# A change to a kernel

A Trainium2 kernel in raw Bass. Each change is traced through the code before it is run; then its result is given, and at the end why.

## The inputs

The reference program's inputs, by name, type and shape:

~~~text
x: float32 [1, 128, 128]
ctx_1024: float32 [1, 2048, 128]
mask_Bx1x1xS2_if1: int32 [1, 1, 1, 2048]
L0_xattn_w_sim: float32 [384]
L0_xattn_b_sim: float32 [1]
L0_xattn_W_qv: float32 [512, 128]
L0_xattn_b_qv: float32 [128]
L0_attn_Wq: float32 [128, 128]
L0_attn_bq: float32 [128]
L0_attn_Wk: float32 [128, 128]
L0_attn_bk: float32 [128]
L0_attn_Wv: float32 [128, 128]
L0_attn_bv: float32 [128]
L0_attn_Wo: float32 [128, 128]
L0_attn_bo: float32 [128]
L0_ffn_q_w: float32 [128, 128]
L0_ffn_q_b: float32 [128]
L0_ffn_k_w: float32 [128, 64]
L0_ffn_k_b: float32 [64]
L0_ffn_v_w: float32 [128, 64]
L0_ffn_v_b: float32 [64]
L0_ffn_o_w: float32 [128, 128]
L0_ffn_o_b: float32 [128]
L0_ffn_router_w: float32 [128, 8]
L0_ffn_router_b: float32 [8]
L0_ffn_w1: float32 [8, 128, 256]
L0_ffn_b1: float32 [8, 256]
L0_ffn_w2: float32 [8, 256, 128]
L0_ffn_b2: float32 [8, 128]
L1_xattn_Wq: float32 [128, 128]
L1_xattn_bq: float32 [128]
L1_xattn_Wk: float32 [128, 128]
L1_xattn_bk: float32 [128]
L1_xattn_Wv: float32 [128, 128]
L1_xattn_bv: float32 [128]
L1_xattn_Wo: float32 [128, 128]
L1_xattn_bo: float32 [128]
L1_attn_qkv_weight: float32 [384, 128]
L1_attn_proj_weight: float32 [128, 128]
L1_attn_proj_bias: float32 [128]
L1_ffn_q_nw: float32 [255, 128]
L1_ffn_q_nb: float32 [255]
L1_ffn_q_w1: float32 [256, 128, 16]
L1_ffn_q_b1: float32 [256, 16]
L1_ffn_q_w2: float32 [256, 16, 128]
L1_ffn_q_b2: float32 [256, 128]
L1_ffn_k_nw: float32 [255, 128]
L1_ffn_k_nb: float32 [255]
L1_ffn_k_w1: float32 [256, 128, 16]
L1_ffn_k_b1: float32 [256, 16]
L1_ffn_k_w2: float32 [256, 16, 128]
L1_ffn_k_b2: float32 [256, 128]
L1_ffn_v_nw: float32 [255, 128]
L1_ffn_v_nb: float32 [255]
L1_ffn_v_w1: float32 [256, 128, 16]
L1_ffn_v_b1: float32 [256, 16]
L1_ffn_v_w2: float32 [256, 16, 128]
L1_ffn_v_b2: float32 [256, 128]
L1_ffn_f_nw: float32 [255, 128]
L1_ffn_f_nb: float32 [255]
L1_ffn_f_w1: float32 [256, 128, 16]
L1_ffn_f_b1: float32 [256, 16]
L1_ffn_f_w2: float32 [256, 16, 128]
L1_ffn_f_b2: float32 [256, 128]
L2_xattn_W_q: float32 [128, 128]
L2_xattn_W_k: float32 [128, 128]
L2_xattn_W_v: float32 [128, 128]
L2_xattn_W_o: float32 [128, 128]
L2_xattn_b_o: float32 [128]
L2_attn_Wqkv: float32 [384, 128]
L2_attn_Wout: float32 [128, 128]
L2_attn_Wpos: float32 [16, 4]
L2_attn_coeffs: float32 [4, 101]
L2_ffn_ln1_scale: float32 [128]
L2_ffn_ln1_bias: float32 [128]
L2_ffn_w_qkv: float32 [128, 384]
L2_ffn_b_qkv: float32 [384]
L2_ffn_w_attnproj: float32 [128, 128]
L2_ffn_b_attnproj: float32 [128]
L2_ffn_ln2_scale: float32 [128]
L2_ffn_ln2_bias: float32 [128]
L2_ffn_w_gate: float32 [128, 8]
L2_ffn_b_gate: float32 [8]
L2_ffn_w_fc: float32 [8, 128, 512]
L2_ffn_b_fc: float32 [8, 512]
L2_ffn_w_fcproj: float32 [8, 512, 128]
L2_ffn_b_fcproj: float32 [8, 128]
L3_xattn_w_kv: float32 [128, 2048]
L3_xattn_w_q: float32 [128, 1024]
L3_xattn_w_out1: float32 [1024, 128]
L3_xattn_w_out2: float32 [128, 128]
L3_xattn_gamma: float32 [128]
L3_attn_Wq: float32 [128, 128]
L3_attn_Wk: float32 [128, 128]
L3_attn_Wv: float32 [128, 128]
L3_attn_Wm1: float32 [32, 128]
L3_attn_bm1: float32 [32]
L3_attn_Wm2: float32 [16, 32]
L3_attn_bm2: float32 [16]
L3_attn_Wproj: float32 [128, 128]
L3_attn_Wfc: float32 [512, 128]
L3_attn_Wcp: float32 [128, 512]
L3_ffn_conf_w: float32 [8, 128]
L3_ffn_conf_b: float32 [8]
L3_ffn_gate_w: float32 [8, 512, 128]
L3_ffn_up_w: float32 [8, 512, 128]
L3_ffn_down_w: float32 [8, 128, 512]
L3_ffn_wealth: float32 [8]
~~~

## The kernel

This version passes the check below. Parts that the changes do not touch are left out, as marked.

~~~python
from contextlib import ExitStack
import numpy as np
import concourse.bass as bass
from concourse import mybir
F32 = mybir.dt.float32
BF16 = mybir.dt.bfloat16
F32R = mybir.dt.float32r
I32 = mybir.dt.int32
ALU = mybir.AluOpType
ACT = mybir.ActivationFunctionType
AX = mybir.AxisListType
P = 128
CTX = 2048
KT_N = CTX // P
BANK = 512
NB = CTX // BANK
H = 16
E = 8
# ... lines 19 to 26 left out
HIDDEN = -2.0 ** 99
PAIRS = H // 2
PW = 18
# ... lines 30 to 36 stand in the diff
         ("hm4", H), ("bm8", P), ("bm4", P), ("before", E * E), ("gather", 15 * 16),
         ("flip", P), ("hm32", 4), ("hm32m", 4), ("strip", 2 * P - 8),
# ... lines 39 to 66 left out
        self.sem, self.order, self.value, self.taken = sem, [], {}, 0
    def plan(self, *names):
        for n in names:
            assert n not in self.value, n
            self.order.append(n)
            self.value[n] = len(self.order)
    def at(self, name):
        return self.value[name]
    def now(self, name):
        assert self.order[self.taken] == name, (self.order[self.taken], name)
        self.taken += 1
        return 1
def build(nc, dram, out, scratch):
    ctx = ExitStack()
    with ctx:
        def sb(name, shape, dt=F32):
            return ctx.enter_context(nc.sbuf_tensor(name, shape, dt))
        def sem(name):
            return ctx.enter_context(nc.semaphore(name))
        ps = ctx.enter_context(nc.psum_tensor("banks", [P, 8, BANK], F32))
        tiles = {n: sb("p_" + n, [P, width(PACKS[n])]) for n in ("first", "const", "cols", "w_a")}
        rows_t = sb("p_rows", [P, width(ROWS)])
        REG = 8192
# ... lines 90 to 92 left out
        keysT = sb("keysT", [P, CTX])
        values_at = -(-nc.sbuf_base // 32) * 32
        values_t = sb("values", [P, KT_N * VW + 16])
        probs = sb("probs", [P, 2, CTX])
# ... lines 97 to 101 left out
        xnT = sb("xnT", [P, P])
# ... lines 103 to 111 left out
        half = sb("half", [P, 2])
        one = sb("one", [P, P])
# ... lines 114 to 121 left out
        seen = sb("seen", [P, 4])
        nmax = sb("nmax", [P, H])
        wsum = sb("wsum", [P, NB, H])
        vaug = sb("vaug", [P, H * 9 + 32])
# ... lines 126 to 135 stand in the diff
        nbias = shared[:, 8 * P:8 * P + 4 * NODES]
        U = ps[:, 6, :]
        at = {}
# ... lines 139 to 159 left out
        sbq = sb("sbq", [P, CTX])
        def over(name, shape, offset):
            return nc.alloc_sbuf_tensor_at(name, shape, F32R, offset=offset)
        keys_r = {"l1x": over("keys_l1x", [P, 4, CTX], region_at + 4 * REG),
                  "l2x": over("keys_l2x", [P, 4, CTX], region_at + 8 * REG)}
        query_r = over("query_r", [P, CTX], sbq_at)
# ... lines 166 to 174 left out
        ident = at["ident"]
        T, V, A, G = (Steps(sem(n)) for n in ("tensor_steps", "vector_steps", "scalar_steps", "gpsimd_steps"))
        PS, PU, PV, PX = (Steps(sem(n)) for n in ("peak_scores", "turned_scores", "weighed_units", "turned_shifts"))
        VM, VL, VQ, VO = (Steps(sem(n)) for n in ("peaks_found", "quad_peaks", "shifts_placed", "quads_taken"))
        GX, AP_ = (Steps(sem(n)) for n in ("shifts_split", "units_weighted"))
        v_link, a_link, g_link = sem("vector_link"), sem("scalar_link"), sem("gpsimd_link")
# ... lines 181 to 187 stand in the diff
        linked = {"v": 0, "a": 0, "g": 0}
# ... lines 189 to 196 left out
        def gl(pool, ins):
            linked["g"] += 1
            ins.then_inc(g_link, 1)
            pool.wait_ge(g_link, linked["g"])
# ... lines 201 to 206 left out
        def mm(o, lhsT, rhs, start=True, stop=True):
            return nc.tensor.matmul(o, lhsT, rhs, start=start, stop=stop)
        def tr(o, i, n=P):
            return nc.tensor.transpose(o, i, ident[0:n, 0:n])
        def bc(ap, axis, shape):
            return ap.unsqueeze(axis).broadcast_to(shape)
# ... lines 213 to 232 stand in the diff
            load("first", tiles["first"][:, :], dram["first"])
            load("mask", keysT[96:97, :].bitcast(I32), dram["mask"])
            load("cols", tiles["cols"][:, :], dram["cols"])
            load("ctxT", ctxT[:, :], dram["ctxT"])
            load("rows", rows_t[:, :], dram["rows"].partition_broadcast(P))
# ... lines 238 to 249 stand in the diff
            load("w_b", region[:, w_b_at:w_b_at + width(W_B)], dram["w_b"])
            load("w_c", region[:, w_b_at + width(W_B):2 * REG], dram["w_c"])
            sp.wait_ge(T.sem, T.at(("o", "k")))
            stack_keys(sp, "l2x", wide_high)
            sp.wait_ge(T.sem, T.at(("o", "f")))
            load("w_l2f", region[:, 0:REG], dram["w_l2f"])
            sp.wait_ge(bias_out, 16)
            sp.wait_ge(V.sem, V.at("l1f.x"))
            hankel = bass.AP(scratch.tensor, 0, [[1, P], [255, H], [1, P]])
            load("bias", biases.rearrange("p (h t) -> p h t", h=H), hankel)
            sp.wait_ge(V.sem, V.at("l2x.o"))
            load("ctx2", values[:, :, 0:P], dram["ctx"])
            load("l2f_b2", b2rows, dram["l2f_b2"].partition_broadcast(P))
            sp.wait_ge(T.sem, T.at(("l3x", "pv", H // 2 - 1, 3)))
            load("w_l3f", region[:, 0:REG], dram["w_l3f"])
            sp.wait_ge(T.sem, T.at(("l3x", "w", H - 1)))
# ... lines 266 to 272 left out
        def norm_vector(dve, tag, src, eps=EPS):
# ... lines 274 to 285 left out
        def turn_tensor(pe, tag, src, ready, bank=7, n=P):
            pe.wait_ge(V.sem, V.at(ready))
            tr(ps[0:n, bank, 0:P], src, P).then_inc(T.sem, T.now(tag + ".turned"))
        def turn_vector(dve, tag, dst, bank=7, n=P):
# ... lines 290 to 305 left out
        SCALAR_TURNS = 2
# ... lines 307 to 334 left out
        def evacuated(eng, tag, g, c):
            steps = A if c < SCALAR_TURNS else V
            eng.wait_ge(steps.sem, steps.at((tag, "e", g, c)))
        def ctx_tensor(pe, tag, nh, score, weigh_tile, last=None):
            def scores(h, *quarters):
                if h == nh:
                    return
                for b in quarters:
                    n = NB * h + b - RING
                    if n >= 0:
                        pe.wait_ge(A.sem, A.at((tag, "x", n // NB, n % NB)))
                    score(h, b).then_inc(T.sem, T.now((tag, "s", h, b)))
# ... lines 347 to 354 left out
            def weigh(g, c):
                evacuated(pe, tag, g, c)
                for j in range(4):
                    m = weigh_tile(g, 4 * c + j, probsT[:, c, j * P:(j + 1) * P])
                m.then_inc(T.sem, T.now((tag, "pv", g, c)))
# ... lines 360 to 385 left out
        def ctx_vector(dve, tag, nh, scale, between=None):
# ... lines 387 to 506 left out
            vl(dve, nc.vector.tensor_tensor(small2[:, :], small2[:, :], at["before"], ALU.mult))
# ... lines 508 to 520 left out
        def moe_tensor(pe, tag, w_in, w_gate, w_out, xT, per, midway=None):
# ... lines 522 to 548 left out
        def moe_scalar(act, tag, func, bias):
            for g in range(tag_groups[tag]):
# ... lines 551 to 556 left out
                else:
                    if g >= 2:
                        act.wait_ge(T.sem, T.at((tag, "o", g - 2)))
                    for j in range(4):
                        m = nc.scalar.activation(probs[:, 1, o + j * P:o + (j + 1) * P], ps[:, g % 2, j * P:(j + 1) * P],
                                                 func, bias=bias[:, 4 * g + j:4 * g + j + 1])
# ... lines 563 to 583 left out
        def hidden_vector(dve, g):
            z = shared[96:97, :]
            vl(dve, nc.vector.tensor_reduce(seen[96:97, 0:1], z, AX.X, ALU.min))
# ... lines 587 to 594 stand in the diff
            vl(dve, nc.vector.tensor_tensor_reduce(tC[:, :], xn[:, :], at["w1"], 1.0, 0.0, ALU.mult, ALU.add,
                                                   small4[:, 0:1]))
        ramped, steps = probs[0:4, 0, 0:64], probs[0:64, 0, 64:64 + H]
        def distance_tensor(pe, i):
# ... lines 599 to 605 left out
            else:
                mm(ps[0:H, 7, 128:128 + 255], steps, at["dist"][0:64, :]).then_inc(T.sem, T.now("d.3"))
        def distance_vector(dve, i):
            dve.wait_ge(T.sem, T.at(f"d.{i}"))
            o, src = ((ramped, ps[0:4, 5, 256:320]), (steps, ps[0:64, 6, 256:256 + H]),
                      (dists[:, :], ps[0:H, 7, 128:128 + 255]))[i - 1]
            nc.vector.tensor_copy(o, src).then_inc(V.sem, V.now(f"d.{i}"))
        def l0x():
# ... lines 614 to 667 left out
            def _(dve):
# ... lines 669 to 678 left out
                nc.vector.tensor_tensor(s[:, 2:3], s[:, 1:2], nmax[:, 0:1],
                                        ALU.subtract).then_inc(V.sem, V.now("l0x.t"))
                dve.wait_ge(T.sem, T.at("l0x.row"))
                nc.vector.tensor_reduce(s[0:1, 4:5], ps[0:1, 0, 0:P], AX.X, ALU.max,
                                        negate=True).then_inc(V.sem, V.now("l0x.rowmax"))
                dve.wait_ge(A.sem, A.at("l0x.rowexp"))
                vl(dve, nc.vector.reciprocal(s[0:1, 6:7], s[0:1, 5:6]))
                nc.vector.tensor_scalar(tC[0:1, :], tC[0:1, :], s[0:1, 6:7], None,
                                        ALU.mult).then_inc(V.sem, V.now("l0x.row"))
# ... lines 688 to 702 left out
            @on("act")
# ... lines 704 to 711 stand in the diff
                                     accum_out=s[0:1, 5:6]).then_inc(A.sem, A.now("l0x.rowexp"))
            @on("pool")
            def _(pool):
                norm_gpsimd(pool, tag)
                loaded(pool, "first")
                loaded(pool, "const")
                nc.gpsimd.tensor_copy(identb[:, :], ident)
                nc.gpsimd.tensor_copy(causalb[:, :], at["causal"]).then_inc(G.sem, G.now("prelude"))
# ... lines 720 to 726 stand in the diff
                    nc.gpsimd.tensor_copy(quad_rows[:, 112 + 16 * i:128 + 16 * i], tmp18[:, 18 * i:18 * i + 16])
                    nc.gpsimd.tensor_copy(quad_sums[:, 112 + 16 * i:128 + 16 * i].rearrange("p (i c) -> p i c", c=8),
# ... lines 729 to 742 stand in the diff
            start_plan(tag)
            T.plan("d.2", "l0a.qkv", "mask.any", "d.3")
            V.plan("d.2", ("l1x", "low", 0), "l0a.v", "mask", "l0a.q", "l0a.k", "d.3")
            T.plan(("l1x", "kp", 2))
            turn_plan("l0a.q")
            V.plan(("l1x", "low", 1))
            T.plan("l0a.kv", ("l1x", "kp", 3))
# ... lines 750 to 756 stand in the diff
            def _(pe):
                for b in (0, 1):
                    keys_tensor(pe, "l1x", at["w_l1x_k"], b, 2 + b)
# ... lines 760 to 762 left out
# ... lines 763 to 768 stand in the diff
                keys_tensor(pe, "l1x", at["w_l1x_k"], 2, 2)
# ... lines 770 to 772 left out
                pe.wait_ge(V.sem, V.at(("l1x", "low", 1)))
                keys_tensor(pe, "l1x", at["w_l1x_k"], 3, 3)
# ... lines 775 to 789 left out
            def _(dve):
                dve.wait_ge(V.sem, V.at("l0x.x"))
# ... lines 792 to 804 stand in the diff
# ... lines 805 to 816 left out
            def _(act):
# ... lines 818 to 823 stand in the diff
# ... lines 824 to 850 left out
                values_tensor(pe, "l1x", at["w_l1x_v"], (0, 1, 2, 3), (None,) * 4)
                pe.wait_ge(V.sem, V.at("l0f.qkv"))
                pe.wait_ge(A.sem, A.at(("l1x", "v", 3)))
# ... lines 854 to 912 left out
        def mix_vector(dve, tag, comb, base, biases=True):
# ... lines 914 to 918 left out
            src = base
            for e in range(E):
                last = e == E - 1
# ... lines 922 to 928 left out
                src = dst
# ... lines 930 to 939 left out
        def keys_vector(dve, tag, bias, b, bank, high):
# ... lines 941 to 946 left out
            m.then_inc(V.sem, V.now((tag, "low", b)))
# ... lines 948 to 950 left out
        def values_tensor(pe, tag, wv, banks, after):
            for b in range(4):
                if after[b] is not None:
                    pe.wait_ge(V.sem, V.at((tag, "low", after[b])))
# ... lines 955 to 958 left out
        def values_scalar(act, tag, banks):
            for b in range(4):
                act.wait_ge(T.sem, T.at((tag, "vp", b)))
                o = values_t[:, 4 * b * VW:4 * (b + 1) * VW].rearrange("p (u w) -> p u w", w=PW)
                nc.scalar.copy(o[:, :, 0:16], ps[:, banks[b], :].rearrange("p (u w) -> p u w", w=16)).then_inc(
                    A.sem, A.now((tag, "v", b)))
        def shift_gpsimd(pool, tag, q):
            s = q % 2
# ... lines 967 to 1003 stand in the diff
                if masked:
# ... lines 1005 to 1055 stand in the diff
                    return mm(ps[:, 1, 0:P], quad_sums[:, 112 - 32 * q:240 - 32 * q], taken_quad(q), q == 0,
                              q == QUADS - 1)
                for k in range(9):
# ... lines 1059 to 1081 stand in the diff
                mm(ps[:, 3, 0:P], tB[:, :], w("o")).then_inc(T.sem, T.now(tag + ".y"))
                keep(4, 6)
# ... lines 1084 to 1138 stand in the diff
                m = nc.vector.tensor_tensor(tB[:, :], ps[:, 0, 0:P], tC[:, :], ALU.mult)
# ... lines 1140 to 1142 left out
                m.then_inc(V.sem, V.now(tag + ".o"))
# ... lines 1144 to 1173 stand in the diff
            tag = "l1a"
# ... lines 1175 to 1185 left out
            def _(pe):
# ... lines 1187 to 1193 left out
                mm(ps[:, 2, 0:P], xnT[:, :], w[:, 2 * P:3 * P]).then_inc(T.sem, T.now("l1a.qkv"))
# ... lines 1195 to 1197 left out
                mm(ps[:, 4, 0:P], tB[:, :], one[:, :]).then_inc(T.sem, T.now("l1a.kv"))
# ... lines 1199 to 1296 left out
        def walk_vector(dve, first, count, name, place=0):
# ... lines 1298 to 1325 left out
        def l1f():
# ... lines 1327 to 1348 left out
            V.plan("l1f.y")
# ... lines 1350 to 1355 stand in the diff
            @on("pe")
            def _(pe):
# ... lines 1358 to 1367 left out
                    keys_tensor(pe, "l2x", at["w_b.l2x_k"], b, 3 + b)
                values_tensor(pe, "l2x", at["w_b.l2x_v"], (7, 3, 4, 5), (None, 0, 1, 2))
                pe.wait_ge(A.sem, A.at(("l2x", "v", 3)))
# ... lines 1371 to 1380 left out
                mm(logits(0), xnT[:, :], nodew[:, 3 * NODES:4 * NODES]).then_inc(T.sem, T.now("l1f.nodef"))
# ... lines 1382 to 1427 left out
            def _(act):
# ... lines 1429 to 1432 left out
                    tree_scalar(act, n)
# ... lines 1434 to 1439 stand in the diff
                norm_gpsimd(pool, "l1f")
                pool.wait_ge(V.sem, V.at("l1f.sd"))
                nc.gpsimd.tensor_tensor(mv[:, 3:4], mv[:, 2:3], half[:, 1:2], ALU.pow).then_inc(G.sem, G.now("l1f.sd"))
                pool.wait_ge(V.sem, V.at("l1f.xx"))
                nc.gpsimd.tensor_tensor(mv[:, 3:4], mv[:, 2:3], half[:, 0:1], ALU.pow).then_inc(G.sem, G.now("l1f.xx"))
# ... lines 1445 to 1726 left out
                def score(h, b):
                    hi, lo = query_r[:, h * P:(h + 1) * P], query_lo[:, h * P:(h + 1) * P]
                    c = slice(b * BANK, (b + 1) * BANK)
                    mm(ps[:, b, :], hi, ctx_hi[:, c], True, False)
                    mm(ps[:, b, :], hi, ctx_lo[:, c], False, False)
                    return mm(ps[:, b, :], lo, ctx_hi[:, c], False, True)
                def scores(h, half):
                    if h:
                        pe.wait_ge(A.sem, A.at((tag, "x", h - 1, half)))
                    for b in (2 * half, 2 * half + 1):
                        m = score(h, b)
                    m.then_inc(T.sem, T.now((tag, "s", h, half)))
# ... lines 1739 to 1746 left out
                def weigh(p, cs):
                    if p == 0 and 0 in cs:
                        pe.wait_ge(V.sem, V.at(("l3x.qlo", 1)))
                    if p >= 2 and 0 in cs:
                        pe.wait_ge(V.sem, V.at((tag, "a", 2 * p - 3)))
                    o = ps[:, 6 + p % 2, 0:2 * P]
                    for c in cs:
                        pe.wait_ge(V.sem, V.at((tag, "e", 2 * p + 1, c)))
                        for t in range(4 * c, 4 * c + 4):
                            hi, lo = (of[:, t, :, :].rearrange("p a b -> p (a b)") for of in (weights_hi, weights_lo))
                            rhi, rlo = rows_hi[:, t * P:(t + 1) * P], rows_lo[:, t * P:(t + 1) * P]
                            mm(o, rhi, hi, t == 0, False)
                            mm(o, rhi, lo, False, False)
                            m = mm(o, rlo, hi, False, t == KT_N - 1)
                        m.then_inc(T.sem, T.now((tag, "pv", p, c)))
# ... lines 1762 to 1897 left out
        def l3a():
# ... lines 1899 to 2011 left out
            def _(act):
                act.wait_ge(T.sem, T.at("l3a.z"))
                act.wait_ge(V.sem, V.at("l3a.nb"))
                nc.scalar.activation(tB[0:H, :], ps[0:H, 7, 0:P], ACT.Exp, bias=s[0:H, 0:1],
                                     scale=-1.0).then_inc(A.sem, A.now("l3a.z"))
# ... lines 2017 to 2026 left out
        def l3f():
# ... lines 2028 to 2048 left out
            def _(dve):
# ... lines 2050 to 2057 left out
                nc.vector.tensor_reduce(s[:, 40:41], s[:, 16:24], AX.X, ALU.max, negate=True).then_inc(V.sem, V.now("l3f.bm"))
# ... lines 2059 to 2072 left out
            def _(act):
                act.wait_ge(V.sem, V.at("l3f.conf"))
                nc.scalar.activation(s[:, 8:16], s[:, 0:8], ACT.Exp, scale=-1.0).then_inc(A.sem, A.now("l3f.conf"))
                act.wait_ge(V.sem, V.at("l3f.bm"))
                nc.scalar.activation(s[:, 0:8], s[:, 16:24], ACT.Exp, bias=s[:, 40:41]).then_inc(A.sem, A.now("l3f.w"))
# ... lines 2078 to 2082 left out
        tmp18 = sb("halves", [P, 36])
# ... lines 2084 to 2089 stand in the diff
        l0x()
# ... lines 2091 to 2104 left out
        def _(sp):
            sp.wait_ge(V.sem, V.at("l3f.x"))
            nc.sync.dma_start(out, xs[:, 1 - x_at["l3f"], :]).then_inc(stored, 16)
            sp.wait_ge(stored, 16)
# ... lines 2109 to 2145 left out
    c["before"] = np.tile((e[None, :] < e[:, None]).reshape(1, E * E), (P, 1))
# ... lines 2147 to 2164 left out
def packed(inputs):
# ... lines 2166 to 2176 left out
        return np.ascontiguousarray(np.concatenate(got, axis=1))
# ... lines 2178 to 2181 left out
        return np.concatenate([m, np.zeros_like(m)], axis=2).reshape(-1, P)
# ... lines 2183 to 2242 left out
~~~

## The check

Each version is built for the chip and then run in the instruction-level simulator with its race detector on. The run must end, and the outputs must be finite and agree with the reference within bounds. A version can fail by a data race, a semaphore race, a deadlock, NaN or inf, wrong values, a read of memory that it has not written, or a refusal by the build. The simulator fills memory that was never written with NaN and refuses most reads of bytes that still belong to an earlier tile.

## Change 1, to the kernel above

~~~diff
--- before.py
+++ after.py
@@ -30,7 +30,8 @@
 VW = PAIRS * PW
 QUADS = H // 4
 UNITS = KT_N
-SHOWN = 105
+ROWS_OF = 27
+PEAKS = 8 * QUADS
 LEAD = 11
 FIRST = [("ident", P)]
 CONST = [("causal", P), ("cos", P), ("sin", P), ("tri", P), ("iota1", P), ("hm8", H),
@@ -126,10 +127,11 @@
         quad_rows = sb("quad_rows", [P, 240])
         quad_sums = sb("quad_sums", [P, 240])
         own = sb("own", [P, 2])
-        peaks = sb("peaks", [P, 2, 8])
+        peaks = sb("peaks", [P, 2, NB, 4])
         lows = sb("lows", [P, 2, 4])
-        shifts = sb("shifts", [P, 2, 32])
-        shift_rows = sb("shift_rows", [P, 4])
+        row_mask = sb("row_mask", [P, 2])
+        part_sign = sb("part_sign", [P, 2, 2])
+        bias_rows = sb("bias_rows", [4, P])
         values = values_t[:, 0:CTX].rearrange("p (t n) -> p t n", n=P)
         shared = sb("shared", [P, 16 * P])
         nodew = shared[:, 0:4 * NODES]
@@ -181,7 +183,8 @@
         loads = {n: sem("loaded_" + n) for n in
                  ("x", "first", "const", "cols", "rows", "w_a", "ctxT", "ctx", "mask", "w_l0f", "l0f_b2", "node",
                   *("leaf1_" + t for t in "qkvf"),
-                  *("leaf2_" + t for t in "qkvf"), "w_b", "w_c", "w_l2f", "l2f_b2", "w_l3f", "w_l3d", "ctx2", "bias", "keys_l1x", "keys_l2x")}
+                  *("leaf2_" + t for t in "qkvf"), "w_b", "w_c", "w_l2f", "l2f_b2", "w_l3f", "w_l3d", "ctx2", "bias", "rows_l1x", "rows_l2x",
+                  *(f"keys_{c}{t}" for c in ("l1x", "l2x") for t in range(4)))}
         load_n = {}
         stored = sem("stored")
         bias_out = sem("bias_stored")
@@ -213,20 +216,24 @@
         x_at = {n: i % 2 for i, n in enumerate(STAGES)}
         def stack_keys(sp, tag, high):
             sp.wait_ge(V.sem, V.at((tag, "low", 3)))
+            if tag == "l2x":
+                for g in range(4):
+                    r = slice(32 * g + 24, 32 * g + ROWS_OF)
+                    load("rows_l2x", keys_r[tag][r, :, :].rearrange("p t (a b) -> p (t a) b", b=P).bitcast(F32),
+                         bc(one[r, :], 1, [ROWS_OF - 24, 4 * KT_N, P]))
             for t in range(4):
                 for part in range(3):
-                    src = (high if part < 2 else keysT[:, :])[32 * t:32 * t + 32, :]
-                    load("keys_" + tag, keys_r[tag][32 * part:32 * part + 32, t, :].bitcast(F32), src)
-                if tag == "l1x" and t:
-                    load("keys_" + tag, keys_r[tag][96:97, t, :].bitcast(F32), keys_r[tag][96:97, 0, :].bitcast(F32))
-            if tag == "l2x":
-                load("keys_" + tag, keys_r[tag][96:SHOWN, :, :].rearrange("p t (a b) -> p (t a) b", b=P).bitcast(F32),
-                     bc(one[96:SHOWN, :], 1, [SHOWN - 96, 4 * KT_N, P]))
+                    src = high if part < 2 else keysT[:, :]
+                    for g in range(4):
+                        row = 32 * g + 8 * part
+                        load(f"keys_{tag}{t}", keys_r[tag][row:row + 8, t, :].bitcast(F32).rearrange("p (a b) -> p a b", a=2),
+                             src[32 * t + 8 * g:32 * t + 8 * g + 8, :].rearrange("p (a b) -> p a b", a=2))
         def load(name, dst, src):
             load_n[name] = load_n.get(name, 0) + 16
             nc.sync.dma_start(dst, src).then_inc(loads[name], 16)
         def loaded(eng, name):
-            eng.wait_ge(loads[name], {"node": 32, "keys_l1x": 15 * 16, "keys_l2x": 13 * 16}.get(name, 16))
+            count = 12 if name.startswith("keys_") else {"node": 2, "rows_l1x": 4, "rows_l2x": 4}.get(name, 1)
+            eng.wait_ge(loads[name], 16 * count)
         @on("sp")
         def _(sp):
             load("x", xs[:, 0, :], dram["x"])
@@ -238,12 +245,17 @@
             load("ctx", values, dram["ctx"])
             load("w_a", tiles["w_a"][:, :], dram["w_a"])
             load("const", tiles["const"][:, :], dram["const"])
+            sp.wait_ge(V.sem, V.at("mask.row"))
+            sp.wait_ge(A.sem, A.at(("shown", 3)))
+            for g in range(4):
+                load("rows_l1x", keys_r["l1x"][32 * g + 24:32 * g + 25, :, :].bitcast(F32),
+                     bc(keysT[96:97, :], 1, [1, 4, CTX]))
             load("w_l0f", region[:, 2 * REG:2 * REG + width(W_L0F)], dram["w_l0f"])
             load("l0f_b2", b2rows, dram["l0f_b2"].partition_broadcast(P))
             sp.wait_ge(V.sem, V.at("d.3"))
             nc.sync.dma_start(scratch, dists[:, :]).then_inc(bias_out, 16)
             stack_keys(sp, "l1x", shared[:, :])
-            loaded(sp, "keys_l1x")
+            loaded(sp, "keys_l1x3")
             load("node", nodew, dram["node"])
             load("node", nbias, dram["nbias"].partition_broadcast(P))
             sp.wait_ge(V.sem, V.at("l1x.o"))
@@ -587,8 +599,7 @@
             nc.vector.tensor_scalar(seen[96:97, 1:2], seen[96:97, 0:1], -1.0, 1.0, ALU.mult,
                                     ALU.add).then_inc(V.sem, V.now("mask.any"))
             dve.wait_ge(V.sem, V.at("mask.any"))
-            dve.wait_ge(A.sem, A.at(("shown", 0)))
-            nc.vector.tensor_scalar(keys_r["l1x"][96:97, 0, :], z, seen[96:97, 1:2], HIDDEN, ALU.mult,
+            nc.vector.tensor_scalar(keysT[96:97, :], z, seen[96:97, 1:2], HIDDEN, ALU.mult,
                                     ALU.mult).then_inc(V.sem, V.now("mask.row"))
             loaded(dve, "rows")
             nc.vector.tensor_tensor(xb[:, :], xs[:, x_at["l0x"], :], at["l0x_b"], ALU.add)
@@ -704,8 +715,8 @@
             def _(act):
                 act.wait_ge(G.sem, G.at("const"))
                 for t in range(4):
-                    nc.scalar.copy(keys_r["l1x"][96:128, t, :].rearrange("p (a b) -> p a b", b=P),
-                                   bc(one[96:128, :], 1, [32, KT_N, P])).then_inc(A.sem, A.now(("shown", t)))
+                    nc.scalar.copy(keys_r["l1x"][:, t, :].rearrange("p (a b) -> p a b", b=P),
+                                   bc(one[:, :], 1, [P, KT_N, P])).then_inc(A.sem, A.now(("shown", t)))
                 ctx_scalar(act, tag, 1, 1.0)
                 act.wait_ge(V.sem, V.at("l0x.rowmax"))
                 nc.scalar.activation(tC[0:1, :], ps[0:1, 0, 0:P], ACT.Exp, bias=s[0:1, 4:5],
@@ -720,7 +731,6 @@
                 four = ident.rearrange("p (j c) -> p j c", c=32)
                 nc.gpsimd.memset(quad_rows[:, :], 0.0)
                 nc.gpsimd.memset(quad_sums[:, :], 0.0)
-                nc.gpsimd.memset(shifts[:, :, :], 0.0)
                 for i in range(2):
                     gl(pool, nc.gpsimd.tensor_tensor(tmp18[:, 18 * i:18 * i + 18], four[:, i, 0:18], four[:, 2 + i, 0:18],
                                                      ALU.add))
@@ -729,14 +739,24 @@
                                           bc(tmp18[:, 18 * i + 16:18 * i + 18], 2, [P, 2, 8]))
                 gl(pool, nc.gpsimd.tensor_tensor(own[:, :], at["hm32"][:, 0:2], tmp18[:, 16:18], ALU.add))
                 gl(pool, nc.gpsimd.tensor_tensor(own[:, :], own[:, :], tmp18[:, 34:36], ALU.add))
-                nc.gpsimd.memset(shifts[:, :, 0:1].rearrange("p s c -> p (s c)"), 1.0)
-                gl(pool, nc.gpsimd.memset(shift_rows[:, :], 0.0))
-                gl(pool, nc.gpsimd.tensor_tensor(shift_rows[:, :], ident[:, 97:101], ident[:, 101:105], ALU.add))
-                nc.gpsimd.tensor_tensor(shift_rows[:, :], shift_rows[:, :],
-                                        ident[:, 96:97].broadcast_to([P, 4]), ALU.add)
+                nc.gpsimd.memset(row_mask[:, 1:2], 0.0)
+                row = ident.rearrange("p (g c) -> p g c", g=4)[:, :, 24:25]
+                hm = at["hm32"]
+                nc.gpsimd.tensor_copy(part_sign[:, 1, 0:1], hm[:, 1:2])
+                nc.gpsimd.tensor_tensor(part_sign[:, 1, 1:2], hm[:, 0:1], hm[:, 1:2], ALU.subtract)
+                gl(pool, nc.gpsimd.tensor_tensor(row_mask[:, 0:1], row[:, 0, :], row[:, 1, :], ALU.add))
+                nc.gpsimd.tensor_tensor(part_sign[:, 1, 1:2], part_sign[:, 1, 1:2], hm[:, 2:3], ALU.add)
+                for g in (2, 3):
+                    gl(pool, nc.gpsimd.tensor_tensor(row_mask[:, 0:1], row_mask[:, 0:1], row[:, g, :], ALU.add))
                 pool.wait_ge(T.sem, T.at(("l0x", "pv", 0, 3)))
                 nc.gpsimd.memset(values_t[:, 0:KT_N * VW].rearrange("p (u w) -> p u w", w=PW)[:, :, 16:18],
                                  1.0).then_inc(G.sem, G.now("pairs"))
+        def regroup(src, name):
+            for t in range(4):
+                c = slice(t * P, (t + 1) * P)
+                m = nc.scalar.copy(at["w_l0x"][:, c].rearrange("p (g r d) -> p g r d", g=4, r=4),
+                                   src[:, c].rearrange("p (r g d) -> p g r d", r=4, g=4))
+            m.then_inc(A.sem, A.now(name))
         def l0a():
             tag = "l0a"
             T.plan(*(("l1x", "kp", b) for b in (0, 1)))
@@ -750,7 +770,7 @@
             V.plan("l0a.kv")
             T.plan("l0a.c")
             V.plan(("l1x", "low", 2), "l0a.c", ("l1x", "low", 3))
-            A.plan(*(("l1x", "k", b) for b in range(NB)))
+            A.plan(*(("l1x", "k", b) for b in range(NB)), "l1x.wq")
             T.plan("l0a.y")
             V.plan("l0a.x")
             @on("pe")
@@ -763,6 +783,8 @@
                 for i, w in ((0, "q"), (1, "k"), (4, "v")):
                     m = mm(ps[:, i, 0:P], xnT[:, :], at["w_l0a_" + w])
                 m.then_inc(T.sem, T.now("l0a.qkv"))
+                mm(ps[0:4, 5, 320:320 + P].rearrange("p (g r d) -> p g r d", g=4, r=4), at["l1x_bq"],
+                   ident.rearrange("p (r g d) -> p g r d", r=4, g=4))
                 mm(ps[:, 5, 300:301], one[96:97, :], seen[96:97, 1:2]).then_inc(T.sem, T.now("mask.any"))
                 distance_tensor(pe, 3)
                 pe.wait_ge(V.sem, V.at(("l1x", "low", 0)))
@@ -792,13 +814,15 @@
                 loaded(dve, "const")
                 start_vector(dve, tag, at["l0a_bo"])
                 distance_vector(dve, 2)
+                loaded(dve, "rows_l1x")
                 keys_vector(dve, "l1x", at["l1x_bk"], 0, 2, shared)
                 dve.wait_ge(T.sem, T.at("l0a.qkv"))
                 nc.vector.tensor_tensor(tC[:, :], ps[:, 4, 0:P], at["l0a_bv"], ALU.add).then_inc(V.sem, V.now("l0a.v"))
                 dve.wait_ge(T.sem, T.at("mask.any"))
+                nc.vector.tensor_copy(bias_rows[:, :], ps[0:4, 5, 320:320 + P])
                 vl(dve, nc.vector.tensor_copy(seen[:, 2:3], ps[:, 5, 300:301]))
-                nc.vector.tensor_scalar(seen[:, 0:1], seen[:, 2:3], float(1.0 / np.sqrt(P)), None, ALU.mult)
-                nc.vector.tensor_scalar(seen[:, 3:4], seen[:, 2:3], float(-1.0 / np.sqrt(P)), None,
+                dve.wait_ge(G.sem, G.at("pairs"))
+                nc.vector.tensor_scalar(part_sign[:, 0, :], part_sign[:, 1, :], seen[:, 2:3], None,
                                         ALU.mult).then_inc(V.sem, V.now("mask"))
                 rotate(dve, ps[:, 0, 0:P], at["l0a_bq"], tA, "l0a.q")
                 rotate(dve, ps[:, 1, 0:P], at["l0a_bk"], tB, "l0a.k")
@@ -818,6 +842,8 @@
                 loaded(act, "cols")
                 for b in range(NB):
                     keys_scalar(act, "l1x", at["l1x_bk"], b, 2 + b % 2, shared)
+                act.wait_ge(T.sem, T.at("l0x.y"))
+                regroup(at["w_l1x_q"], "l1x.wq")
             @on("pool")
             def _(pool):
                 norm_gpsimd(pool, tag)
@@ -967,37 +993,40 @@
             pool.wait_ge(VL.sem, VL.at((tag, q)))
             if q >= 2:
                 pool.wait_ge(PX.sem, PX.at((tag, q - 2)))
-            gl(pool, nc.gpsimd.tensor_copy(shifts[:, s, 1:5].bitcast(F32R), lows[:, s, :]))
-            nc.gpsimd.tensor_tensor(shifts[:, s, 5:9], lows[:, s, :], shifts[:, s, 1:5],
+            of = shifts[:, s, :].rearrange("p (g c) -> p g c", c=32)
+            gl(pool, nc.gpsimd.tensor_copy(of[:, :, 25].bitcast(F32R), lows[:, s, :]))
+            nc.gpsimd.tensor_tensor(of[:, :, 26], lows[:, s, :], of[:, :, 25],
                                     ALU.subtract).then_inc(GX.sem, GX.now((tag, q)))
         def cross(tag, before, w, scale, masked, q_bias, v_bias, o_bias, pack):
-            V.plan(tag + ".ones")
             start_plan(tag)
-            T.plan(tag + ".q")
-            A.plan(tag + ".qhi")
-            V.plan(tag + ".qs", (tag, "q", 0))
-            G.plan(*((tag, "q", t) for t in range(1, 4)))
-            PS.plan(*((tag, h, a) for h in range(H) for a in range(2)))
-            VM.plan(*((tag, h, a) for h in range(H) for a in range(2)))
+            for i in range(2):
+                T.plan((tag + ".q", i))
+                A.plan((tag + ".qhi", i))
+                V.plan((tag + ".qs", i))
+            PS.plan(*((tag, k) for k in range(PEAKS)))
+            VM.plan(*((tag, k) for k in range(PEAKS)))
             for steps in (VL, GX, PX, VQ, VO):
                 steps.plan(*((tag, q) for q in range(QUADS)))
-            for steps in (PU, PV, AP_):
+            for steps in (PU, AP_):
                 steps.plan(*((tag, u) for u in range(QUADS * UNITS)))
+            PV.plan(*((tag, w, half) for w in range(QUADS * UNITS // 4) for half in range(2)))
             T.plan(tag + ".o")
             V.plan(tag + ".o")
             T.plan(tag + ".y")
             V.plan(tag + ".x")
             keys = keys_r[tag]
-            hi = keysT[:, 3 * BANK:]
-            heads = at["hm32m"]
+            packed = query_r[:, 0:BANK]
+            thirds = (slice(0, P), slice(P, 4 * P))
+            sign = part_sign[:, 0 if masked else 1, :]
             last = QUADS * UNITS
             def taken_quad(q):
-                return keysT[:, q * P:(q + 1) * P]
+                return sbq[:, BANK + q * P:BANK + (q + 1) * P]
             def turned(q):
-                return ps[96:128, 1 if q else 6, 0:P]
-            def spread(engine, t):
-                return engine.tensor_tensor(query_r[:, 4 * t * P:4 * (t + 1) * P].rearrange("p (h n) -> p h n", h=4),
-                                            bc(hi[:, t * P:(t + 1) * P], 1, [P, 4, P]), bc(heads, 2, [P, 4, P]), ALU.mult)
+                return ps[:, 1 if q else 6, 0:P]
+            def product(i):
+                return ps[:, 4 + i, thirds[i]]
+            def group(g):
+                return slice(32 * g, 32 * g + ROWS_OF)
             @on("pe")
             def _(pe):
                 loaded(pe, pack)
@@ -1005,51 +1034,65 @@
                     pe.wait_ge(V.sem, V.at(before))
                 keep(18, 0)
                 start_tensor(pe, tag)
+                pe.wait_ge(A.sem, A.at(tag + ".wq"))
                 pe.wait_ge(V.sem, V.at(tag + ".xn.T"))
                 for t in range(4):
-                    m = mm(ps[:, 4, t * P:(t + 1) * P], w("q")[:, t * P:(t + 1) * P], xnT[:, :])
-                m.then_inc(T.sem, T.now(tag + ".q"))
-                loaded(pe, "keys_" + tag)
+                    o = ps[:, 5 if t else 4, t * P:(t + 1) * P]
+                    m = mm(o, at["w_l0x"][:, t * P:(t + 1) * P], xnT[:, :], True, not masked)
+                    if masked:
+                        m = mm(o, bias_rows[:, :], ident[0:4, t:t + 1].broadcast_to([4, P]), False, True)
+                    if t in (0, 3):
+                        m.then_inc(T.sem, T.now((tag + ".q", t // 3)))
+                loaded(pe, "rows_" + tag)
                 def peak(k):
-                    h, a = k // 2, k % 2
-                    if h >= H:
+                    q, c, a = k // 8, k % 8 // 2, k % 2
+                    if k >= PEAKS:
                         return
-                    if h % 4 == 0 and a == 0:
-                        queries = G if h else V
-                        pe.wait_ge(queries.sem, queries.at((tag, "q", h // 4)))
-                    if h:
-                        pe.wait_ge(VM.sem, VM.at((tag, h - 1, a)))
-                    if h % 4 == 1 and h > 4 and not a:
-                        pe.wait_ge(VQ.sem, VQ.at((tag, h // 4 - 1)))
-                    for b in (2 * a, 2 * a + 1):
-                        m = mm(ps[:, b, :], query_r[0:SHOWN, h * P:(h + 1) * P],
-                               keys[0:SHOWN, h // 4, b * BANK:(b + 1) * BANK])
-                    m.then_inc(PS.sem, PS.now((tag, h, a)))
+                    if k % 8 == 0:
+                        loaded(pe, f"keys_{tag}{q}")
+                    if k in (0, 8):
+                        pe.wait_ge(V.sem, V.at((tag + ".qs", k // 8)))
+                    if k >= 2:
+                        pe.wait_ge(VM.sem, VM.at((tag, k - 2)))
+                    if k > 8 and k % 8 == 2:
+                        pe.wait_ge(VQ.sem, VQ.at((tag, q - 1)))
+                    for g in (2 * a, 2 * a + 1):
+                        m = mm(ps[:, g, :], packed[group(g), q * P:(q + 1) * P],
+                               keys[group(g), q, c * BANK:(c + 1) * BANK])
+                    m.then_inc(PS.sem, PS.now((tag, k)))
                 def turn(q):
                     pe.wait_ge(GX.sem, GX.at((tag, q)))
                     if 0 < q < QUADS - 1:
-                        pe.wait_ge(VM.sem, VM.at((tag, 4 * q + 4, 0)))
+                        pe.wait_ge(VM.sem, VM.at((tag, 8 * q + 8)))
                     mm(turned(q), shifts[:, q % 2, :], ident).then_inc(PX.sem, PX.now((tag, q)))
-                def score(u):
-                    q, t = u // UNITS, u % UNITS
-                    if t == 0:
+                def scores(u):
+                    q, c = u // UNITS, u % UNITS // 4
+                    if u % UNITS == 0:
                         pe.wait_ge(VQ.sem, VQ.at((tag, q)))
-                    if u >= 3:
-                        pe.wait_ge(AP_.sem, AP_.at((tag, u - 3)))
-                    mm(ps[:, 4 + u % 3, :], keys[0:SHOWN, q, t * P:(t + 1) * P],
-                       query_r[0:SHOWN, 4 * q * P:4 * (q + 1) * P]).then_inc(PU.sem, PU.now((tag, u)))
-                def weigh(u):
-                    q, t = u // UNITS, u % UNITS
-                    if t == 0 and q:
+                    for j in range(4):
+                        t = 4 * c + j
+                        for i in range(2):
+                            g = (u + i) % 4
+                            if j == 0 and u + i >= 3:
+                                pe.wait_ge(AP_.sem, AP_.at((tag, u + i - 3)))
+                            m = mm(ps[:, 4 + (u + i) % 3, j * P:(j + 1) * P], keys[group(g), q, t * P:(t + 1) * P],
+                                   packed[group(g), q * P:(q + 1) * P])
+                            if j == 3:
+                                m.then_inc(PU.sem, PU.now((tag, u + i)))
+                def weigh(w, half):
+                    q, c = w // 4, w % 4
+                    if c == 0 and q and not half:
                         pe.wait_ge(VO.sem, VO.at((tag, q - 1)))
-                    pe.wait_ge(AP_.sem, AP_.at((tag, u)))
-                    for i in range(2):
-                        j = 2 * (t % 2) + i
-                        v = t * VW + (2 * q + i) * PW
-                        m = mm(ps[32 * j:32 * j + 32, 7, 0:2 * P], values_t[:, v:v + 32],
-                               probs[:, u % 8 // 4, u % 4 * BANK + i * 2 * P:u % 4 * BANK + (i + 1) * 2 * P],
-                               t < 2, t >= KT_N - 2)
-                    m.then_inc(PV.sem, PV.now((tag, u)))
+                    pe.wait_ge(AP_.sem, AP_.at((tag, 4 * w + 3)))
+                    of = probs[:, w % 2, :].rearrange("p (g j n) -> p g j n", g=4, j=4)
+                    for j in (2 * half, 2 * half + 1):
+                        t = 4 * c + j
+                        for i in range(2):
+                            r = 32 * (2 * (t % 2) + i)
+                            v = t * VW + (2 * q + i) * PW
+                            m = mm(ps[r:r + 32, 7, 0:2 * P].rearrange("p (h n) -> p h n", h=2), values_t[:, v:v + 32],
+                                   of[:, 2 * i:2 * i + 2, j, :], t < 2, t >= KT_N - 2)
+                    m.then_inc(PV.sem, PV.now((tag, w, half)))
                 def fold(q):
                     pe.wait_ge(VO.sem, VO.at((tag, q)))
                     mm(ps[:, 0, 0:P], quad_rows[:, 112 - 32 * q:240 - 32 * q], taken_quad(q), q == 0, q == QUADS - 1)
@@ -1059,23 +1102,22 @@
                     peak(k)
                 turn(0)
                 peak(9)
-                score(0)
-                score(1)
+                scores(0)
                 peak(10)
                 for v in range(last // 2):
                     q, c = v // 8, v % 8
                     if v < last // 2 - 1:
-                        score(2 * v + 2)
-                        score(2 * v + 3)
+                        scores(2 * v + 2)
                     if c == 6 and q + 1 < QUADS:
                         turn(q + 1)
                     peak(v + LEAD)
-                    weigh(2 * v)
-                    weigh(2 * v + 1)
+                    if v:
+                        weigh((v - 1) // 2, (v - 1) % 2)
                     if v == last // 2 - 2:
-                        pe.wait_ge(VM.sem, VM.at((tag, H - 1, 1)))
+                        pe.wait_ge(VM.sem, VM.at((tag, PEAKS - 1)))
                         for i in range(QUADS - 1):
                             fold(i)
+                weigh(last // 4 - 1, 1)
                 fold(QUADS - 1).then_inc(T.sem, T.now(tag + ".o"))
                 keep(18, 6)
                 pe.wait_ge(V.sem, V.at(tag + ".o"))
@@ -1084,55 +1126,42 @@
             @on("dve")
             def _(dve):
                 dve.wait_ge(V.sem, V.at(before))
-                loaded(dve, "keys_" + tag)
-                nc.vector.memset(hi[96:128, :], 1.0 if masked else 0.0).then_inc(V.sem, V.now(tag + ".ones"))
                 start_vector(dve, tag, o_bias)
-                dve.wait_ge(A.sem, A.at(tag + ".qhi"))
-                low = hi[32:64, :]
-                if masked:
-                    for t in range(4):
-                        c = slice(t * P, (t + 1) * P)
-                        m = nc.vector.scalar_tensor_tensor(low[:, c], ps[32:64, 4, c], q_bias[32:64, t:t + 1], low[:, c],
-                                                           ALU.add, ALU.subtract)
-                else:
-                    m = nc.vector.tensor_tensor(low, ps[32:64, 4, :], low, ALU.subtract)
-                m.then_inc(V.sem, V.now(tag + ".qs"))
-                dve.wait_ge(V.sem, V.at(tag + ".qs"))
-                spread(nc.vector, 0).then_inc(V.sem, V.now((tag, "q", 0)))
-                def peak(h, a):
-                    if h >= H:
+                for i in range(2):
+                    dve.wait_ge(A.sem, A.at((tag + ".qhi", i)))
+                    o = packed[:, thirds[i]]
+                    nc.vector.scalar_tensor_tensor(o, product(i), sign[:, 0:1], o.bitcast(F32), ALU.mult,
+                                                   ALU.add).then_inc(V.sem, V.now((tag + ".qs", i)))
+                def peak(k):
+                    if k >= PEAKS:
                         return
-                    dve.wait_ge(PS.sem, PS.at((tag, h, a)))
-                    i = 2 * (h % 4) + a
-                    nc.vector.tensor_reduce(peaks[:, h // 4 % 2, i:i + 1], ps[:, 2 * a:2 * a + 2, :], AX.XY, ALU.max,
-                                            negate=True).then_inc(VM.sem, VM.now((tag, h, a)))
-                    if i == 7:
-                        q = h // 4
-                        dve.wait_ge(VM.sem, VM.at((tag, h, 1)))
+                    q, c, a = k // 8, k % 8 // 2, k % 2
+                    dve.wait_ge(PS.sem, PS.at((tag, k)))
+                    nc.vector.tensor_reduce(peaks[:, q % 2, c, 2 * a:2 * a + 2], ps[:, 2 * a:2 * a + 2, :], AX.X, ALU.max,
+                                            negate=True).then_inc(VM.sem, VM.now((tag, k)))
+                    if k % 8 == 7:
+                        dve.wait_ge(VM.sem, VM.at((tag, k)))
                         if q >= 2:
                             dve.wait_ge(GX.sem, GX.at((tag, q - 2)))
-                        two = peaks[:, q % 2, :].rearrange("p (h a) -> p h a", a=2)
-                        nc.vector.tensor_tensor(lows[:, q % 2, :], two[:, :, 0], two[:, :, 1], ALU.min).then_inc(
-                            VL.sem, VL.now((tag, q)))
+                        nc.vector.tensor_reduce(lows[:, q % 2, :], peaks[:, q % 2, :, :].rearrange("p c g -> p g c"), AX.X,
+                                                ALU.min).then_inc(VL.sem, VL.now((tag, q)))
                 def place(q):
                     dve.wait_ge(PX.sem, PX.at((tag, q)))
-                    nc.vector.tensor_tensor(
-                        query_r[96:128, 4 * q * P:4 * (q + 1) * P].rearrange("p (h n) -> p h n", h=4),
-                        bc(turned(q), 1, [32, 4, P]), bc(shift_rows[96:128, :], 2, [32, 4, P]),
-                        ALU.mult).then_inc(VQ.sem, VQ.now((tag, q)))
+                    o = packed[:, q * P:(q + 1) * P]
+                    nc.vector.tensor_tensor(o, turned(q), o.bitcast(F32), ALU.add).then_inc(VQ.sem, VQ.now((tag, q)))
                 def take(q):
-                    dve.wait_ge(PV.sem, PV.at((tag, q * UNITS + UNITS - 1)))
+                    dve.wait_ge(PV.sem, PV.at((tag, 4 * q + 3, 1)))
                     vl(dve, nc.vector.tensor_scalar(taken_quad(q), ps[:, 7, 0:P], own[:, 0:1], None, ALU.mult))
                     nc.vector.scalar_tensor_tensor(taken_quad(q), ps[:, 7, P:2 * P], own[:, 1:2], taken_quad(q), ALU.mult,
                                                    ALU.add).then_inc(VO.sem, VO.now((tag, q)))
                 for k in range(9):
-                    peak(k // 2, k % 2)
+                    peak(k)
                 for q in range(QUADS):
                     place(q)
                     for k in range(8 * q + 9, 8 * q + 17):
-                        if q and k == 8 * q + 10:
+                        if q and k == 8 * q + 12:
                             take(q - 1)
-                        peak(k // 2, k % 2)
+                        peak(k)
                 take(QUADS - 1)
                 dve.wait_ge(T.sem, T.at(tag + ".o"))
                 vl(dve, nc.vector.reciprocal(tC[:, :], ps[:, 1, 0:P]))
@@ -1144,30 +1173,21 @@
                 end_vector(dve, tag, ps[:, 3, 0:P], xb[:, :], tag + ".y")
             @on("act")
             def _(act):
-                act.wait_ge(T.sem, T.at(tag + ".q"))
-                loaded(act, "keys_" + tag)
-                if masked:
-                    for t in range(4):
-                        c = slice(t * P, (t + 1) * P)
-                        m = nc.scalar.activation(hi[0:96, c].bitcast(F32R), ps[0:96, 4, c], ACT.Identity,
-                                                 bias=q_bias[0:96, t:t + 1])
-                else:
-                    m = nc.scalar.copy(hi[0:96, :].bitcast(F32R), ps[0:96, 4, :])
-                m.then_inc(A.sem, A.now(tag + ".qhi"))
+                for i in range(2):
+                    act.wait_ge(T.sem, T.at((tag + ".q", i)))
+                    nc.scalar.activation(packed[:, thirds[i]], product(i), ACT.Identity, scale=sign[:, 1:2],
+                                         bias=row_mask[:, 0:1] if masked else row_mask[:, 1:2]).then_inc(
+                                             A.sem, A.now((tag + ".qhi", i)))
                 for u in range(last):
                     act.wait_ge(PU.sem, PU.at((tag, u)))
                     if u >= 8:
-                        act.wait_ge(PV.sem, PV.at((tag, u - 8)))
+                        act.wait_ge(PV.sem, PV.at((tag, u // 4 - 2, 1)))
                     nc.scalar.activation(probs[:, u % 8 // 4, u % 4 * BANK:(u % 4 + 1) * BANK], ps[:, 4 + u % 3, :], ACT.Exp,
-                                         scale=seen[:, 0:1] if masked else scale).then_inc(AP_.sem, AP_.now((tag, u)))
+                                         scale=scale).then_inc(AP_.sem, AP_.now((tag, u)))
             @on("pool")
             def _(pool):
                 norm_gpsimd(pool, tag)
-                if not masked:
-                    nc.gpsimd.memset(shifts[:, :, 0:1].rearrange("p s c -> p (s c)"), 0.0)
-                pool.wait_ge(V.sem, V.at(tag + ".qs"))
-                for t in range(1, 4):
-                    spread(nc.gpsimd, t).then_inc(G.sem, G.now((tag, "q", t)))
+                gl(pool, nc.gpsimd.memset(shifts[:, :, :], 0.0))
                 for q in range(QUADS):
                     shift_gpsimd(pool, tag, q)
         def l1a():
@@ -1350,6 +1370,7 @@
             turn_plan("l1f.y")
             T.plan("l1f.nodef")
             V.plan("l1f.pathf")
+            A.plan("l2x.wq")
             tree_plan("f", True)
             V.plan("l1f.x")
             s = small4
@@ -1434,6 +1455,9 @@
                 act.wait_ge(V.sem, V.at("l1f.m"))
                 nc.scalar.activation(tF[:, :], ps[:, 0, 0:P], ACT.Exp, bias=s[:, 1:2], scale=float(1.0 / np.sqrt(P)),
                                      accum_out=s[:, 2:3]).then_inc(A.sem, A.now("l1f.p"))
+                loaded(act, "w_b")
+                act.wait_ge(T.sem, T.at(("l1x.q", 1)))
+                regroup(at["w_b.l2x_q"], "l2x.wq")
                 tree_scalar(act, "f", ACT.Gelu)
             @on("pool")
             def _(pool):
@@ -2084,6 +2108,7 @@
         paths = sbq[:, 0:3 * LEAVES].rearrange("p (n k) -> p n k", n=3)
         levels = sbq[:, 3 * LEAVES:3 * LEAVES + 2 * 3 * P].rearrange("p (a k) -> p a k", a=2)
         biases = shared[:, :]
+        shifts = sbq[:, 8 * P:10 * P].rearrange("p (s c) -> p s c", s=2)
         qheads = shared[:, 0:8 * P]
         dists = sb("dists", [H, 255])
         perm = sbq[:, 0:E * P]
~~~

### Trace

1. Hunks in order.
- Constants: `ROWS_OF = 27`, `PEAKS = 32`.
- Tiles: `peaks` reshaped; `row_mask`, `part_sign`, `bias_rows` added; `shifts` moves to `sbq[:, 1024:1280]`.
- Semaphores: `rows_*` and one `keys_{tag}{t}` per quad.
- `stack_keys`: key rows become 32g+8·part; 12 DMAs per t; SP waits `keys_l1x3` before `node`.
- SP: new `rows_l1x` loads from `keysT[96:97]`.
- DVE: the mask row goes to `keysT`.
- ACT: `shown` covers 128 partitions.
- Pool: builds `row_mask`, `part_sign`.
- `regroup` writes `w_l0x`; l0a adds a bias matmul into bank 5.
- `cross`: packed queries, 27-row groups, banks 0-7, new step counts.
- l1f: `l2x.wq`.

2. Mask row. DVE writes `keysT[96:97, :]`. SP waits `mask.row` and `("shown", 3)`, then four DMAs put it in rows 32g+24. Could the keys overwrite `keysT` row 96 before these DMAs read it? `loaded(dve, "rows_l1x")` waits 64 = 4·16 before `keys_vector(..., 0, ...)`, so the low halves come after. The ACT fill of rows 25 and 26 is ordered before the DMAs by `shown`. Nothing SP waits for here depends on a later load: `const` is already issued.

3. Part signs. `own` adds `hm32[:, 0:2]` to rows 16 and 17 of each 32-row block, so `hm32` column c marks (p % 32)//8 == c. Hence `sign` column 1 is +1, -1, +1, 0 for parts 0..3 and column 0 is 1 for part 1. ACT writes scale·q + row_mask; DVE adds column 0 times q. Part 1 becomes q - round(q), parts 0 and 2 keep round(q), row 24 holds 1 when masked. Each pool read-modify-write of `row_mask` goes through `gl`; the last `part_sign` add follows a `gl` wait. DVE waits `G.at("pairs")`, which comes after them. The masked factor `seen[:, 2:3]` moves from the exp scale into q, and the exp then uses `scale`, whose l1x value is passed in a left-out line.

4. Bias. The matmul into `ps[0:4, 5, 320:448]` gives bias_rows[t, m] with the same (g r d) permutation as `regroup`. The increment on `mask.any`, a later matmul, covers it since matmuls complete in order; DVE waits for that before copying. In `cross`, `ident[0:4, t:t+1]` broadcast selects row t, and start/stop are True,False then False,True. Whether PE has waited for the pack that holds `l1x_bq` is in a left-out line.

5. `regroup`. l1x: ACT waits `l0x.y` before overwriting `w_l0x`; the plan puts `l1x.wq` after the four `k` steps, as executed. l2x: waits `w_b` and `("l1x.q", 1)`, so the old readers are done. PE waits `tag + ".wq"` before the product.

6. Peaks and turns. k=0 uses banks 0,1; k=1 banks 2,3; k=2 waits VM(0). Bank g always takes row group g. turn(1) in bank 1 waits VM(16), the last even peak issued (v=6 follows peak(16)). peak(18) waits VQ(1). turn(3) needs VL(3), after VM(31). turn(0) is in bank 6 and scores(2) overwrites it after scores(0) waited VQ(0). These close.

7. Scores and weigh. scores(0): bank 4 with group 0, bank 5 with group 1. scores(2): bank 6, then bank 4 after AP(0). Each reuse waits AP(u-3), so two row tiles never meet in a bank. probs: u=8 waits PV(0,1), issued at v=2; scores(10) at v=4 needs AP(8), reachable. weigh(4,0) at v=9 waits VO(0); take(0) comes after peak(19), issued at v=8, and needs PV(3,1), issued at v=8. Last: weigh(15,0) at v=31, then weigh(15,1), fold(3). PV is planned as 16·2 and consumed as 32. No cycle. Bank 7: start at t=0 covers rows 0-63 and t=1 rows 64-127, each quadrant once.

8. `shifts` overlay. Columns 1024:1280 miss `packed` (0:512) and `taken_quad` (512:1024). The pool zeroes it through `gl` before the first `shift_gpsimd`; col 25 is written with its wait before col 26 reads it. The l2x memset follows that stage's norm, after l1x is over. Closed as far as printed.

9. `stack_keys` source lifetime. For l1x `high` is `shared[:, :]`. For t=0..3, parts 0 and 1 read `shared[32t+8g : +8, :]` by DMA, each t counted on its own `keys_l1x{t}`. Afterwards:
`loaded(sp, "keys_l1x3")`
`load("node", nodew, dram["node"])`
`nodew = shared[:, 0:4 * NODES]` and `nbias` from column 8·P are columns of the same `shared`, on all partitions.

Does 192 on `keys_l1x3` cover t=0..2? Before, `keys_l1x` was one semaphore waited to 15·16, all transfers. Now the 36 DMAs for t=0..2 increment other semaphores, and SP waits for none of those before `node`. PE's waits for t=0..2 occur in `cross`, and SP waits for no PE step between. So a t=0 DMA may be reading `shared[0:8, :]` with no semaphore ordering it before the `node` write to the same bytes.

10. Does the queue order it? The Trainium skill's DMA page says completion is not FIFO per issuing engine and that the completion semaphore is the ordering an author has. It also says that, within one engine's queue, a later completed descriptor implies earlier ones finished reading. All these DMAs have an outer dim of 8, so k=8 on the same eight engines, which on silicon makes the read order plausible. A detector that orders accesses by semaphores has no such edge: 36 transfers, 24 of them reading `shared`, stay unordered against `node`.

11. `keysT` as a DMA source has no such exposure here: `taken_quad` was moved to `sbq` and `hi` is gone, so l1x no longer overwrites `keysT` early.

12. Ranking. Arithmetic, bank reuse and step counts trace clean. The weak place is the `node` load over `shared` guarded only by `keys_l1x3`; the missing edge exists on every schedule, though same-queue read order could excuse it. The forecast is a data race on `shared`, with a pass as the alternative if the detector credits queue order.

Verdict before the run: it fails with a data race (chance of passing: 45 in 100).

### Result

The version passed the check. It also gave the right result on a Trainium2 chip.

## Why change 1 passed

A near version failed with a data race:

~~~text
PsumBankConflict: PSUM bank conflict (core 0): PE WRITE(banks) and the earlier PE WRITE(banks) both use PSUM bank 4, partitions 0-31, and nothing orders them: the earlier instruction is PE instruction #315 and engine PE is only synchronized with PE instructions through #312. PSUM collision: two Tensor Engine matmuls from different row tiles (stationary operands at SBUF partitions 0 and 32, tiling mode 32x128) write the same PSUM bank quadrant (partitions 0-127 and 0-127) without ordering. The PE array runs different row tiles of one tiling mode concurrently; on trn2 this is NRT error 1004 (PSUM_COLLISION) at 4 or more fp32 columns per matmul and silently wrong sums at 1-2 columns.
[cut]
~~~

From that version to this one (the hunks that bear on the fault; 5 others are left out):

~~~diff
--- before.py
+++ after.py
@@ -1065,26 +1066,32 @@
                         pe.wait_ge(VM.sem, VM.at((tag, 8 * q + 8)))
                     mm(turned(q), shifts[:, q % 2, :], ident).then_inc(PX.sem, PX.now((tag, q)))
-                def score(u):
-                    q, t = u // UNITS, u % UNITS
-                    if t == 0:
+                def scores(u):
+                    q, c = u // UNITS, u % UNITS // 4
+                    if u % UNITS == 0:
                         pe.wait_ge(VQ.sem, VQ.at((tag, q)))
-                    if u >= 3:
-                        pe.wait_ge(AP_.sem, AP_.at((tag, u - 3)))
-                    for g in range(4):
-                        m = mm(ps[:, 4 + u % 3, g * P:(g + 1) * P], keys[group(g), q, t * P:(t + 1) * P],
-                               packed[group(g), q * P:(q + 1) * P])
-                    m.then_inc(PU.sem, PU.now((tag, u)))
-                def weigh(u):
-                    q, t = u // UNITS, u % UNITS
-                    if t == 0 and q:
+                    for j in range(4):
+                        t = 4 * c + j
+                        for i in range(2):
+                            g = (u + i) % 4
+                            if j == 0 and u + i >= 3:
+                                pe.wait_ge(AP_.sem, AP_.at((tag, u + i - 3)))
+                            m = mm(ps[:, 4 + (u + i) % 3, j * P:(j + 1) * P], keys[group(g), q, t * P:(t + 1) * P],
+                                   packed[group(g), q * P:(q + 1) * P])
+                            if j == 3:
+                                m.then_inc(PU.sem, PU.now((tag, u + i)))
+                def weigh(w, half):
+                    q, c = w // 4, w % 4
+                    if c == 0 and q and not half:
                         pe.wait_ge(VO.sem, VO.at((tag, q - 1)))
-                    pe.wait_ge(AP_.sem, AP_.at((tag, u)))
-                    for i in range(2):
-                        j = 2 * (t % 2) + i
-                        v = t * VW + (2 * q + i) * PW
-                        m = mm(ps[32 * j:32 * j + 32, 7, 0:2 * P], values_t[:, v:v + 32],
-                               probs[:, u % 8 // 4, u % 4 * BANK + i * 2 * P:u % 4 * BANK + (i + 1) * 2 * P],
-                               t < 2, t >= KT_N - 2)
-                    m.then_inc(PV.sem, PV.now((tag, u)))
+                    pe.wait_ge(AP_.sem, AP_.at((tag, 4 * w + 3)))
+                    of = probs[:, w % 2, :].rearrange("p (g j n) -> p g j n", g=4, j=4)
+                    for j in (2 * half, 2 * half + 1):
+                        t = 4 * c + j
+                        for i in range(2):
+                            r = 32 * (2 * (t % 2) + i)
+                            v = t * VW + (2 * q + i) * PW
+                            m = mm(ps[r:r + 32, 7, 0:2 * P].rearrange("p (h n) -> p h n", h=2), values_t[:, v:v + 32],
+                                   of[:, 2 * i:2 * i + 2, j, :], t < 2, t >= KT_N - 2)
+                    m.then_inc(PV.sem, PV.now((tag, w, half)))
                 def fold(q):
                     pe.wait_ge(VO.sem, VO.at((tag, q)))
~~~

The easiest place to break is PSUM bank ownership in the new `scores`. Keys and packed queries sit in four 32-row groups, so each matmul runs on a row tile. The rule comes from the Trainium skill's PSUM page and from the message: different row tiles may not write one bank quadrant at once.

The near version's `score(u)` ran `for g in range(4)` into `ps[:, 4 + u % 3, g * P:(g + 1) * P]`, so four row tiles wrote one bank back to back with no wait. The message names bank 4 and stationary operands at partitions 0 and 32; groups 0 and 1 of a `score` call with `u % 3 == 0` are the likely pair.

Here `g = (u + i) % 4` is fixed for bank `4 + (u + i) % 3` while `j` runs 0 to 3. For u=0, bank 4 takes group 0 and bank 5 takes group 1. The next owner of bank 4 is unit 3, group 3, and it first meets `pe.wait_ge(AP_.sem, AP_.at((tag, u + i - 3)))`, that is unit 0. That exp follows `PU`, raised by unit 0's `j == 3` matmul.

`peak` is safe for another reason: bank g always takes group g. `weigh` contracts all 128 partitions, so it uses column tiles only.

The trace in hindsight. The close of step 9, that a t=0 DMA may still be reading `shared` when `node` writes it, is false by the read-order rule given below. Step 10 went wrong too, and step 12 rested on both. For `loaded(sp, "keys_l1x3")` before `load("node", nodew, dram["node"])`, it found the queue argument, then assumed a detector that credits only semaphore edges. Nothing printed says so.

The hazard is a write after DMA reads. The skill's DMA page says that, within one queue of one engine, a later descriptor's completion guarantees that earlier ones have finished reading, though not writing. The key copies are all issued from SP with eight-row sides, `row:row + 8` and `32 * t + 8 * g:32 * t + 8 * g + 8`. By the page's rule k is 8, on the lowest eight engines. Waiting for t=3's full 12·16 therefore covers the earlier reads of `shared`. The writes of t=0 to 2 are waited for separately by `loaded(pe, f"keys_{tag}{q}")`.

That the checker credits this order is inferred from the pass; no message shows it. The counts of 36 and 24 are right, and step 7's bank argument holds. The passing version keeps this pattern.

To carry over. When one semaphore is split per transfer, separate later reads of the destinations, which here wait for each transfer's own count, from reuse of the source, which a later transfer's full count can cover on the same HWDGE queue and the same engines. When matmuls move to 32-row groups, check that each PSUM bank quadrant has one row tile of one tiling mode between waits or explicit drains.
